# A change to a kernel

A Trainium2 kernel in raw Bass. Each change is traced through the code before it is run; then its result is given, and at the end why.

## The inputs

The reference program's inputs, by name, type and shape:

~~~text
L0_attn_x: float32 [8, 512, 128]
L0_attn_W_in: float32 [128, 1056]
L0_attn_A_log: float32 [32]
L0_attn_dt_bias: float32 [32]
L0_attn_B_norm_bias: float32 [1, 64]
L0_attn_C_norm_bias: float32 [1, 64]
L0_attn_W_out: float32 [256, 128]
L0_ffn_W_r: float32 [128, 128]
L0_ffn_W_k: float32 [128, 128]
L0_ffn_W_v: float32 [128, 128]
L0_ffn_mu_r: float32 [128]
L0_ffn_mu_k: float32 [128]
~~~

## The kernel

This version passes the check below. Parts that the changes do not touch are left out, as marked.

~~~python
from contextlib import ExitStack
import numpy as np
import concourse.bass as bass
from concourse import mybir
F32 = mybir.dt.float32
F32R = mybir.dt.float32r
I32 = mybir.dt.int32
ALU = mybir.AluOpType
ACT = mybir.ActivationFunctionType
AX_X = mybir.AxisListType.X
B, T, D = 8, 512, 128
L = 64
NC_ = T // L
NQ = B // 2
NT = NC_ * NQ
H, P, R, N = 32, 8, 2, 64
DI = H * P
G3 = R + 1
O_BC, O_Z, O_X, O_S = 0, G3 * N, G3 * N + DI, G3 * N + DI + DI * R
NS = 3 * H
WCOLS = O_S + NS
AK = 8
MAX_A = 68.0 / (0.5 * L / 2)
# ... lines 24 to 39 left out
def constants():
    k, m = np.arange(128)[:, None], np.arange(128)[None, :]
    same, kl, ml = k // L == m // L, k % L, m % L
    mid = L // 2 - 1
    mats = {
        "ident": k == m,
        "centring": (k == m) - 1.0 / D,
        "shift": same & (kl == ml + 1),
        "edge": same & (kl == 0) & (ml == L - 1),
        "masks": np.where(m < L, kl < ml, kl == ml),
# ... lines 50 to 54 left out
        "hot": (kl == m) & (m < L),
# ... lines 56 to 59 left out
def build(nc, x, w_in, a_log, dt_bias, bc_bias, w_out, w_r, w_k, w_v, mu, consts, out, force_general=False):
    ctx = ExitStack()
    with ctx:
        def sb(name, *shape, dt=F32):
            return ctx.enter_context(nc.sbuf_tensor(name, list(shape), dt))
# ... lines 65 to 70 left out
        def wait_past(eng, semaphore, value):
            if not isinstance(value, int) or value > 0:
                eng.wait_ge(semaphore, value)
# ... lines 74 to 78 left out
        x_all = sb("x_all", 128, NT, D)
        xnT_all = sb("xnT_all", 128, NT, 128)
        o_all = sb("o_all", 128, NT, D)
        w_sb = sb("w_sb", 128, WCOLS)
        cm = sb("cm", 128, len(CONSTS), 128)
        wo_sb = sb("wo_sb", 128, 2, D)
        wr_sb = sb("wr_sb", 128, D)
        wk_sb = sb("wk_sb", 128, D)
        wv_sb = sb("wv_sb", 128, D)
        mu_sb = sb("mu_sb", 128, 2)
        one_less_mu = sb("one_less_mu", 128, 2)
# ... lines 90 to 114 left out
        one = sb("one", 128, 1)
        def ps(n):
            return ctx.enter_context(nc.psum_tensor(f"bank{n}", [128, 512], F32))
        bank = [ps(n) for n in range(4)]
# ... lines 119 to 122 left out
        yt_ps, o_ps, fk_ps = bank[3][:, 0:DI], bank[3][:, DI:DI + D], bank[3][:, DI + D:DI + D + H]
        p_ps, scores = bank[4][:, 0:DI], pair[:, :, DI:DI + L]
        y_ps, ffn_ps = (bank[6][:, 0:DI], bank[2][:, 0:DI]), bank[7]
        def ffn_bank(name, u):
            late = {5: (7, 7, 0, 1), 6: (5, 2, 0, 7), 7: (4, 5, 6, 3), 8: (4, 5, 6, 2)}
            return bank[late[u]["tkrv".index(name)]] if u in late else ffn_ps
# ... lines 129 to 144 left out
        TURN_BANKS, SCALAR_BANKS, W_BANKS = (0, 1, 4, 5), (2, 3, 7), (6, 0)
# ... lines 146 to 170 left out
        def half(h):
            return slice(64 * h, 64 * h + 64)
# ... lines 173 to 187 left out
        junk_o = sb("junk_o", 128, D)
# ... lines 189 to 192 left out
        x1 = sb("x1", 128, 2, DI * R)
        xg = sb("xg", 128, 2, DI * R)
        bt = sb("bt", 128, 2, 2, 128)
        sg = sb("sg", 128, 2, R, L)
# ... lines 197 to 204 left out
        yk = sb("yk", 128, DI)
        names = ("x_hi x_lo zbc_ps x_ps bc_ready rotated bc_turned rs_now x_silu z_silu sq_done mse_ready rb_ready w_ready "
                 "zec_ready x1_ready xg_ready t_ps t_sb sg_ps sg_ready p_ps p_added st_ready inter_ps y_ps y_ready ysq_done "
                 "yt_ps yt_sb o_ps o_sb st_zero weights").split()
        S = {n: sem(n) for n in names}
        G = {n: sem("g_" + n) for n in ("oh x1k fk_ps fk_sb s1 y_ps yk p_ps st zero own".split())}
        fst = sb("fst", 128, 4 * NQ, 6)
        fag = sb("fag", 128, 4 * NQ, 2)
        fmo = sb("fmo", 128, 4 * NQ)
        frs = sb("frs", 128, 4 * NQ)
# ... lines 215 to 229 stand in the diff
        s_wo = sem("w_out_centred")
        stored = sem("stored")
        fac_v, fac_p = sem("factors_vector"), sem("factors_pool")
        def valid(c):
            return 0 <= c < NC_
        def tiles_in(c):
            return slice(c * NQ, c * NQ + NQ)
        def lo(u):
            return UNITS[u][0]
        def hi(u):
            return UNITS[u][1] if u >= 0 else 0
        def tiles_in(u):
            return slice(lo(u), hi(u))
        def slot(i):
            return i // NQ % 2 * NQ + i % NQ
        def slots(u):
            return slice(slot(lo(u)), slot(hi(u) - 1) + 1)
        def columns(u):
# ... lines 248 to 253 stand in the diff
            return u - 2 if u < NC_ - 1 else NC_ - 3
        def chunk_of(u):
            return lo(u) // NQ
        def column2(i):
            return i // NQ % 2 * 2 * NQ + i % NQ
        def column3(i):
            return column2(i) + NQ
        rounds = []
        for c in range(2, NC_ + 1):
            rounds.append((column2(lo(c - 2)), column2(lo(c - 2)) + (2 * NQ if c >= 4 else NQ), c - 2, c - 4))
        for u2, u3 in ((7, -1), (8, -1), (-1, 5), (-1, 6), (-1, 7), (-1, 8)):
            first, n = (column2(lo(u2)), n_of(u2)) if u2 >= 0 else (column3(lo(u3)), n_of(u3))
# ... lines 266 to 279 left out
        def _(sp_):
            for c in range(NC_):
                for h in range(2):
                    sp_.dma_start(x_all[64 * h:64 * h + 64, NQ * c:NQ * c + NQ, :],
                                  x.rearrange("(q h) (c l) d -> h c l q d", h=2, l=L)[h, c]).then_inc(s_x[c], 16)
            sp_.dma_start(w_sb[:, 0:O_S], w_in[:, 0:O_S]).then_inc(s_wp, 16)
            sp_.dma_start(cm[:, 2:], consts[:, 256:].rearrange("p (n m) -> p n m", m=128)).then_inc(s_c2, 16)
            for dst, src in ((wo_sb[:], w_out.rearrange("(k p) n -> p k n", p=128)), (wr_sb[:], w_r), (wk_sb[:], w_k),
                             (wv_sb[:], w_v), (mu_sb[:], mu), (bcb_sb[:], bc_bias.partition_broadcast(128))):
                sp_.dma_start(dst, src).then_inc(s_w2, 16)
            def rows(h):
                return out.rearrange("(q h) (c l) d -> h c l q d", h=2, l=L)[h]
# ... lines 292 to 296 left out
            for u in range(NC_ - 1, len(UNITS)):
                sp_.wait_ge(C["outv"], hi(u))
                for h in range(2):
                    sp_.dma_start(rows(h)[NC_ - 1][:, lo(u) % NQ:lo(u) % NQ + n_of(u)],
                                  o_all[64 * h:64 * h + 64, tiles_in(u)]).then_inc(stored, 16)
            sp_.wait_ge(stored, 2 * 16 * len(UNITS))
        @block.gpsimd
        def _(pool):
            pool.dma_start(negA[:], a_log.partition_broadcast(128)).then_inc(s_a, 16)
            pool.dma_start(cm[:, 0:2], consts[:, 0:256].rearrange("p (n m) -> p n m", m=128)).then_inc(s_c, 16)
            pool.dma_start(w_sb[:, O_S:], w_in[:, O_S:]).then_inc(s_w, 16)
            pool.dma_start(dtb_sb[:], dt_bias.partition_broadcast(128)).then_inc(s_dtb, 16)
# ... lines 309 to 315 stand in the diff
                nc.gpsimd.tensor_tensor(rs_all[:, k * AK:k * AK + AK], eps_all[:, k * AK:k * AK + AK], halfn[:, 0:AK],
                                        ALU.pow).then_inc(a_rs, 1)
            def lower_part(n, par):
                pool.wait_ge(S["x_hi"], n + 1)
                if not isinstance(n, int) or n >= 2:
                    pool.wait_ge(S["x_ps"], n - 1)
                    pool.wait_ge(S["zbc_ps"], n - 1)
                nc.gpsimd.tensor_tensor(x_lo[:, par], at(xnT_all, n), x_hi[:, par].bitcast(F32),
                                        ALU.subtract).then_inc(S["x_lo"], 1)
            lower_part(0, 0)
            lower_part(1, 1)
            late_t = slice(SPLIT_AT, NT)
# ... lines 328 to 334 left out
            nc.gpsimd.tensor_scalar(wo_mean[:], wo_mean[:], 1.0 / D, None, ALU.mult).then_inc(s_wo, 1)
# ... lines 336 to 339 left out
            def early(n, par):
# ... lines 341 to 343 left out
                nc.gpsimd.tensor_tensor(mse[:], msb[:, par], of_tile(eps_all, n).broadcast_to([128, R]), ALU.add)\
                    .then_inc(S["mse_ready"], 1)
                pool.wait_ge(S["mse_ready"], n + 1)
                nc.gpsimd.tensor_tensor(rb[:, par], mse[:], halfn[:, 0:R], ALU.pow).then_inc(S["rb_ready"], 1)
            def token_factors(n, par):
# ... lines 349 to 353 left out
                nc.gpsimd.tensor_tensor(wx[:, par].rearrange("p a (h r) -> p (a h) r", r=R),
                                        w2_of(n).unsqueeze(2).broadcast_to([128, 2 * H, R]),
                                        rb[:, par].unsqueeze(1).broadcast_to([128, 2 * H, R]),
                                        ALU.mult).then_inc(S["w_ready"], 1)
            def decayed_z(n, q):
                pool.wait_ge(S["z_silu"], n + 1)
                nc.gpsimd.tensor_tensor(zs[:, q].rearrange("p (h e) -> p h e", e=P),
                                        zs[:, q].rearrange("p (h e) -> p h e", e=P),
                                        at(ec_all, n).unsqueeze(2).broadcast_to([128, H, P]),
                                        ALU.mult).then_inc(S["zec_ready"], 1)
            def state(i, q):
                pool.wait_ge(S["p_added"], i + 1)
                pool.wait_ge(S["inter_ps"], i + 1)
                nc.gpsimd.tensor_tensor(st[:, q].rearrange("p (h e) -> p h e", e=P),
                                        sp[:].rearrange("p (h e) -> p h e", e=P),
                                        at(f_all, i).unsqueeze(2).broadcast_to([128, H, P]),
                                        ALU.mult).then_inc(S["st_ready"], 1)
            def factors(u):
                pool.wait_ge(fac_v, FAC_STEPS * (u + 1))
                nc.gpsimd.tensor_tensor(tokc[:, 7, tiles_in(u)], tokc[:, 6, tiles_in(u)], halfn[:, 0:n_of(u)],
                                        ALU.pow).then_inc(fac_p, 1)
            def rstd(k):
                used, n2, n3 = last_use(k)
                pool.wait_ge(C["mom"], k + 1)
                wait_past(pool, C["norm_bias"], used)
                wait_past(pool, C["normed"], n2)
                wait_past(pool, C["res"], n3)
# ... lines 381 to 393 stand in the diff
                for i in range(lo(u), hi(u))[part]:
                    pool.wait_ge(C["res"], i + 1)
                    nc.gpsimd.tensor_scalar(o_all[:, i], o_all[:, i], fnb[:, column3(i):column3(i) + 1], None,
                                            ALU.add).then_inc(C["outv"], 1)
            def ffn(n):
# ... lines 399 to 405 stand in the diff
            def last_ffn():
                rstd(6)
                carry(6)
                factors(7)
                rstd(7)
                factors(8)
                carry(7)
                rstd(8)
                pool_outputs(4, slice(0, 4))
# ... lines 415 to 441 left out
        def _(act):
            act.wait_ge(s_a, 16)
            nc.scalar.activation(negA[:], negA[:], ACT.Exp).then_inc(s2, 1)
            def copy_in(n, par):
# ... lines 446 to 451 left out
                nc.scalar.activation(x_hi[:, par], at(xnT_all, n), ACT.Copy).then_inc(S["x_hi"], 1)
            def evacuate(n):
                act.wait_ge(a_tr, n + 1)
                nc.scalar.activation(xnT_all[:, 4 * n:4 * n + 4], bank[TURN_BANKS[n % 4]][:], ACT.Copy).then_inc(a_ev, 1)
            def tanh_lam(k):
                act.wait_ge(a_scaled, 2 * (k + 1))
                t = slice(k * AK, k * AK + AK)
                nc.scalar.activation(b_all[:, t], s_all[:, t, H:2 * H], ACT.Tanh, scale=0.5).then_inc(a_tanh, 1)
# ... lines 460 to 464 left out
            nc.scalar.activation(w_s[:], bank[6][:, 0:NS], ACT.Copy).then_inc(s_ws, 1)
# ... lines 466 to 470 left out
            for j in range(2):
                act.wait_ge(s_wc, j + 1)
                nc.scalar.activation(w_hi[:, 480 * j:480 * j + 480], bank[W_BANKS[j]][:, 0:480], ACT.Copy).then_inc(s_whi, 1)
# ... lines 474 to 484 left out
            for j in range(2):
                act.wait_ge(p_cum, 1 + j)
                nc.scalar.activation(ec_all[:, 16 * j:16 * j + 16].rearrange("p t h -> p (t h)"), bank[CUM_BANKS[j]][:],
                                     ACT.Exp, scale=flag[:, 0:1]).then_inc(s2, 1)
                nc.scalar.activation(eg_all[:, 16 * j:16 * j + 16].rearrange("p t h -> p (t h)"), bank[CUM_BANKS[j]][:],
                                     ACT.Exp, scale=flag[:, 1:2]).then_inc(s2, 1)
# ... lines 491 to 497 left out
            def cos_sin(j, t, slots=range(4)):
                act.wait_ge(t_turn[j], TURN_STEPS)
                for slot in slots:
                    src, scale, bias = ((turns, -1.0, halfpi[:, 0:1]), (ang_in, -1.0, 0.0), (ang_in, 1.0, 0.0),
                                        (turns, -1.0, halfpi[:, 0:1]))[slot]
                    nc.scalar.activation(cs_all[:, t, slot * H:slot * H + H], src[:, t], ACT.Sin, scale=scale,
                                         bias=bias).then_inc(s2, 1)
            cos_sin(0, slice(0, NQ))
            def squares(n, par):
# ... lines 507 to 511 left out
                for r in range(R):
                    cols = slice(2 * r * N, (2 * r + 1) * N)
                    nc.scalar.activation(junk[:, cols], bank[0][:, cols], ACT.Square,
                                         scale=float(N) ** -0.5, accum_out=msb[:, par, r:r + 1])
                nc.scalar.activation(junk[:, N:2 * N], bank[0][:, N:2 * N], ACT.Square, scale=float(N) ** -0.5,
                                     accum_out=at(csq_all, n)).then_inc(S["sq_done"], 1)
            def rstd_of(n, par):
                nc.scalar.activation(rsn[:, par:par + 1], of_tile(rs_all, n), ACT.Copy).then_inc(S["rs_now"], 1)
            def x_gate(n, par):
                act.wait_ge(S["rs_now"], n + 1)
                act.wait_ge(S["x_ps"], n + 1)
                nc.scalar.activation(x_ps[:], x_ps[:], ACT.Silu, scale=rsn[:, par:par + 1]).then_inc(S["x_silu"], 1)
            def z_gate(n, q):
# ... lines 525 to 527 left out
                nc.scalar.activation(zs[:, q], bank[0][:, O_Z:O_Z + DI], ACT.Silu, scale=rsn[:, q % 2:q % 2 + 1])\
                    .then_inc(S["z_silu"], 1)
            def turned(n, par):
                act.wait_ge(S["t_ps"], n + 1)
                nc.scalar.activation(bt[:, par].rearrange("p g m -> p (g m)"), t_ps, ACT.Copy).then_inc(S["t_sb"], 1)
            def late_yt(i):
                act.wait_ge(S["yt_ps"], i + 1)
                act.wait_ge(S["o_ps"], i)
                nc.scalar.activation(yt[:].rearrange("p k m -> p (k m)"), yt_ps, ACT.Copy).then_inc(S["yt_sb"], 1)
            def late_ysq(i, par):
                act.wait_ge(S["ysq_done"], i)
                act.wait_ge(S["y_ready"], i + 1)
                nc.scalar.activation(junk_y[:], y[:, par], ACT.Square, scale=float(DI) ** -0.5,
                                     accum_out=at(ysq_all, i)).then_inc(S["ysq_done"], 1)
            def late_o(i):
                act.wait_ge(S["o_ps"], i + 1)
                nc.scalar.activation(at(o_all, i), o_ps, ACT.Copy)
                act.wait_ge(S["o_sb"], i)
                nc.scalar.activation(junk_o[:], o_ps, ACT.Square, scale=float(D) ** -0.5,
                                     accum_out=at(osq_all, i)).then_inc(S["o_sb"], 1)
            def empty_ffn_bank(n):
                c, q = divmod(n, NQ)
                if q == 0 and valid(c - 3):
                    k_relu(c - 3)
                if q == 1 and valid(c - 3):
                    gate_r(c - 3)
                if q == 3 and valid(c - 2):
# ... lines 555 to 572 left out
            def normed(u, part=slice(0, NQ)):
                act.wait_ge(C["norm_bias"], round2(u) + 1)
                wait_past(act, C["tr_ps"], ahead(u) + 1)
                for i in range(lo(u), hi(u))[part]:
                    k = column2(i)
                    nc.scalar.activation(xn2[:, slot(i)], x_all[:, i], ACT.Identity, scale=frs[:, k:k + 1],
                                         bias=fnb[:, k:k + 1]).then_inc(C["normed"], 1)
            def gate_r(u):
                act.wait_ge(C["r_ps"], u + 1)
                wait_past(act, C["f"], hi(ahead(u)))
                nc.scalar.activation(th[:, slots(u)].rearrange("p q d -> p (q d)"), ffn_bank("r", u)[:, 0:n_of(u) * D],
                                     ACT.Tanh, scale=0.5).then_inc(C["th"], 1)
# ... lines 585 to 595 stand in the diff
                nc.scalar.activation(ka[:, columns(u)], ffn_bank("k", u)[:, 0:n_of(u) * 128], ACT.Relu)\
                    .then_inc(C["k_relu"], 1)
            def k_square(u):
                act.wait_ge(C["k_relu"], u + 1)
                nc.scalar.activation(ka[:, columns(u)], ka[:, columns(u)], ACT.Square).then_inc(C["k_act"], 1)
            def outputs(u):
                act.wait_ge(C["norm_bias"], round3(u) + 1)
                act.wait_ge(C["outv"], lo(u))
                for i in range(lo(u), hi(u)):
                    act.wait_ge(C["res"], i + 1)
                    nc.scalar.activation(o_all[:, i], o_all[:, i], ACT.Identity,
                                         bias=fnb[:, column3(i):column3(i) + 1]).then_inc(C["outv"], 1)
            def last_ffn():
                late_o(NT - 2)
                normed(6, slice(0, 2))
                late_yt(NT - 1)
                late_ysq(NT - 1, 1)
                normed(6, slice(2, 4))
                late_o(NT - 1)
                k_relu(5)
# ... lines 616 to 618 left out
                normed(7)
                k_relu(6)
                k_square(6)
                turned_x(7)
                normed(8)
                gate_r(6)
                k_relu(7)
# ... lines 626 to 628 left out
                k_relu(8)
# ... lines 630 to 635 left out
            def ffn(n):
                c, q = divmod(n, NQ)
                if q == 0 and valid(c - 3):
                    k_square(c - 3)
                if q == 1 and valid(c - 2):
                    normed(c - 2)
                if q == 2 and valid(c - 4):
                    outputs(c - 4)
            act.wait_ge(S["st_zero"], 2)
            for n in range(-2, NT):
                step(n, n % NQ)
                ffn(n)
                if n < 0:
                    cos_sin(0, slice(NQ, NT // 2), range(2 * n + 4, 2 * n + 6))
                elif 0 < n < NQ:
                    cos_sin(1, slice(NT // 2, NT), ((0, 1), (2,), (3,))[n - 1])
            last_ffn()
        @block.tensor
        def _(pe):
# ... lines 655 to 657 left out
            def turn_x(n):
                pe.wait_ge(s_x[n], 32)
                wait_past(pe, a_ev, n - 3)
                for t in range(4 * n, 4 * n + 4):
                    mm = nc.tensor.transpose(bank[TURN_BANKS[n % 4]][:, (t % 4) * 128:(t % 4) * 128 + 128], x_all[:, t],
                                             c_("ident"))
                mm.then_inc(a_tr, 1)
            def project_scalars(n):
                pe.wait_ge(a_ev, n + 1)
                wait_past(pe, a_scaled, n - 2)
                for t in range(4 * n, 4 * n + 4):
                    mm = nc.tensor.matmul(bank[SCALAR_BANKS[n % 3]][:, (t % 4) * NS:(t % 4) * NS + NS], xnT_all[:, t], w_s[:],
                                          start=True, stop=True)
                mm.then_inc(a_mm, 1)
# ... lines 672 to 685 left out
            def project_bc(n, par):
# ... lines 687 to 689 left out
                for k, (a, b) in enumerate(parts):
                    mm = nc.tensor.matmul(zbc_ps[:, 0:O_X], a[:, par], b[:, 0:O_X], start=(k == 0), stop=(k == 2))
                mm.then_inc(S["zbc_ps"], 1)
            def project_x(n, par):
# ... lines 694 to 696 left out
                for k, (a, b) in enumerate(parts):
                    mm = nc.tensor.matmul(x_ps[:], a[:, par], b[:, O_X:O_S], start=(k == 0), stop=(k == 2))
                mm.then_inc(S["x_ps"], 1)
# ... lines 700 to 743 left out
            def turn(n, q):
# ... lines 745 to 747 left out
                for k in range(2):
                    mm = nc.tensor.transpose(t_ps[:, 128 * k:128 * k + 128],
                                             turned_bc[:, q, k:k + 2].rearrange("p g n -> p (g n)"), c_("ident"))
                mm.then_inc(S["t_ps"], 1)
            def score(n, par, general):
                pe.wait_ge(S["t_sb"], n + 1)
                pe.wait_ge(S["sg_ready"], n)
                if general:
                    wait_past(pe, G["st"], n * L)
                else:
                    wait_past(pe, S["p_ps"], min(n, NT - NQ))
                for crossed in (1, 0):
                    for r in range(R):
                        h = (r + crossed) % 2
                        mm = nc.tensor.matmul(scores[half(h), r], bt[half(r), par, r, half(h)],
                                              bt[half(r), par, 1 - r, half(h)], start=True, stop=True)
                mm.then_inc(S["sg_ps"], 1)
            def rx(buf, r):
                return buf.rearrange("p (h r e) -> p r h e", r=R, e=P)[:, r]
            def new_state(r, q, x):
                for h in range(2):
                    mm = nc.tensor.matmul(p_ps[half(1 - h)], turned_bc[half(h), q, 2 * r], rx(x, r)[half(h)],
                                          start=(r == 0), stop=(r == R - 1))
                return mm
            def from_state(par, state, stop):
                for h in range(2):
                    mm = nc.tensor.matmul(y_ps[par][half(h)], bt[half(1 - h), par, h, half(h)], state[half(1 - h)],
                                          start=True, stop=stop)
                return mm
            def within_chunk(par, a, r, x, start, stop):
                for h in range(2):
                    mm = nc.tensor.matmul(y_ps[par][half(h)], sg[half(h), a, r], rx(x, r)[half(h)], start=start,
                                          stop=stop)
                return mm
            def state_part(n):
                if n >= NQ:
                    pe.wait_ge(S["st_ready"], n - NQ + 1)
                else:
                    pe.wait_ge(S["st_zero"], 2)
# ... lines 787 to 790 left out
            def mix(n, q, par):
                def earlier_tokens(r):
                    within_chunk(par, 0, r, x1[:, par], start=False, stop=False)
                def own_token(r):
                    return within_chunk(par, 1, r, xg[:, par], start=False, stop=(r == R - 1))
                def next_state(r):
                    if carries(n):
                        mm = new_state(r, q, x1[:, par])
                        if r == R - 1:
                            mm.then_inc(S["p_ps"], 1)
                pe.wait_ge(S["inter_ps"], n + 1)
                pe.wait_ge(S["x1_ready"], n + 1)
                pe.wait_ge(S["y_ready"], n)
                pe.wait_ge(S["sg_ready"], n + 1)
                pe.wait_ge(S["p_added"], min(n, NT - NQ))
                earlier_tokens(0)
                next_state(0)
                earlier_tokens(1)
                next_state(1)
                pe.wait_ge(S["xg_ready"], n + 1)
                own_token(0)
                if n + 1 < NT:
                    state_part(n + 1)
                own_token(1).then_inc(S["y_ps"], 1)
            def mix_general(i, q, par):
                def gate():
                    nc.tensor.matmul(scores[:, 1, 0:1], c_("ident"), one[:], start=True, stop=True)
                def token(t):
                    n = i * L + t
# ... lines 820 to 831 left out
                    for r in range(R):
                        mm = new_state(r, q, xk[:])
                    mm.then_inc(G["p_ps"], 1)
# ... lines 835 to 839 left out
                wait_past(pe, G["st"], i * L)
# ... lines 841 to 843 left out
                steps(pe, L, token, first=1 if i == 0 else 0)
                pe.wait_ge(G["yk"], (i + 1) * L)
                for r in range(R):
                    mm = within_chunk(par, 1, r, xg[:, par], start=(r == 0), stop=(r == R - 1))
                mm.then_inc(S["y_ps"], 1)
            def y_turn(i, par):
                pe.wait_ge(S["y_ready"], i + 1)
                pe.wait_ge(S["o_sb"], i)
                for k in range(2):
                    mm = nc.tensor.transpose(yt_ps[:, k * 128:k * 128 + 128], y[:, par, k * 128:k * 128 + 128],
                                             c_("ident"))
                mm.then_inc(S["yt_ps"], 1)
            def y_out(i):
                pe.wait_ge(S["yt_sb"], i + 1)
                if i == 0:
                    pe.wait_ge(s_wo, 4)
# ... lines 860 to 867 stand in the diff
                    pe.wait_ge(S["weights"], 4)
                elif u < 6:
                    pe.wait_ge(C["f"], hi(u - 1))
# ... lines 871 to 903 stand in the diff
                    pe.wait_ge(S["bc_ready"], NT)
                    pe.wait_ge(S["z_silu"], NT)
                elif u == 6:
                    pe.wait_ge(C["th"], 6)
                elif u == 7:
                    pe.wait_ge(S["y_ready"], NT)
                else:
# ... lines 911 to 921 stand in the diff
                    pe.wait_ge(S["xg_ready"], NT)
                elif u == 6:
                    pe.wait_ge(C["k_relu"], 6)
                elif u == 7:
                    pe.wait_ge(S["o_sb"], NT)
                else:
                    pe.wait_ge(C["k_relu"], 7)
                for k, i in enumerate(range(lo(u), hi(u))):
                    mm = nc.tensor.matmul(ffn_bank("v", u)[:, k * D:k * D + D], ka[:, slot(i) * 128:slot(i) * 128 + 128],
# ... lines 931 to 939 stand in the diff
                project_k(6, general)
                project_v(5)
                turn_normed(7)
                project_r(6)
                project_v(6)
                project_k(7, general)
                turn_normed(8)
                project_r(7)
                project_v(7)
                project_k(8, general)
                project_r(8)
                project_v(8)
            def ffn(n, general):
                c, q = divmod(n, NQ)
                if q == 0 and valid(c - 3):
                    project_r(c - 3)
                if q == 1 and valid(c - 3):
                    project_v(c - 3)
                if q == 2 and valid(c - 2):
                    turn_normed(c - 2)
                if q == 3 and valid(c - 2):
                    project_k(c - 2, general)
            def step(n, general):
# ... lines 963 to 971 left out
                if within(n):
                    (mix_general if general else mix)(n, q, par)
                elif not general:
# ... lines 975 to 995 left out
        def _(dve):
            vec = nc.vector
            def first_stats(k):
# ... lines 999 to 1005 left out
                vec.tensor_tensor(mo[:, 1], st8[:, :, 2], st8[:, :, 5], ALU.add).then_inc(a_mo, 1)
# ... lines 1007 to 1009 left out
                vec.scalar_tensor_tensor(out=mo[:, 3], in0=mo[:, 2], scalar=float(D // 4), in1=mo[:, 1], op0=ALU.mult,
                                         op1=ALU.add).then_inc(a_mo, 1)
                dve.wait_ge(a_mo, base + 4)
                vec.tensor_scalar(eps_all[:, k * AK:k * AK + AK], mo[:, 3], 1.0 / D, float(EPS_LN), ALU.mult, ALU.add)\
                    .then_inc(a_mo, 1)
            def scaled(k):
                dve.wait_ge(a_rs, k + 1)
                for n in (2 * k, 2 * k + 1):
                    t = slice(4 * n, 4 * n + 4)
                    dve.wait_ge(a_mm, n + 1)
                    vec.tensor_tensor(s_all[:, t], bank[SCALAR_BANKS[n % 3]][:, 0:4 * NS].rearrange("p (t s) -> p t s", t=4),
                                      rs_all[:, t].unsqueeze(2).broadcast_to([128, 4, NS]), ALU.mult).then_inc(a_scaled, 1)
                t = slice(k * AK, k * AK + AK)
                dve.wait_ge(a_scaled, 2 * k + 2)
                vec.tensor_tensor(dt_all[:, t], s_all[:, t, 0:H], dtb_sb[:].unsqueeze(1).broadcast_to([128, AK, H]),
                                  ALU.add).then_inc(a_dt, 1)
# ... lines 1026 to 1041 left out
            for j in range(2):
                dve.wait_ge(s_whi, j + 1)
                cols = slice(480 * j, 480 * j + 480)
                vec.tensor_tensor(w_lo[:, cols], bank[W_BANKS[j]][:, 0:480], w_hi[:, cols].bitcast(F32), ALU.subtract)\
                    .then_inc(s_split, 1)
            tiles_of = lambda j: slice(16 * j, 16 * j + 16)
            vec.memset(pre3[:, 0:NQ], 0.0).then_inc(t_pre, 1)
            for j in range(2):
                dve.wait_ge(a_exp, 2 * j + 2)
                dt = dt_all[:, tiles_of(j)]
                vec.tensor_scalar(dt, dt, 1e9, 1.0, ALU.min, ALU.add).then_inc(t_min, 1)
            dve.wait_ge(a_tanh, NT // AK)
            vec.tensor_scalar(b_all[:], b_all[:], 0.5, 0.5, ALU.mult, ALU.add).then_inc(t_sig, 1)
            dve.wait_ge(a_rs, NT // AK)
            vec.tensor_scalar(eps_all[:], eps_all[:], EPS_RMS, None, ALU.mult).then_inc(s_eps, 1)
            def step_sizes(j):
# ... lines 1058 to 1061 left out
                vec.tensor_tensor(la_all[:, tiles_of(j)], dt, negA[:].unsqueeze(1).broadcast_to([128, 16, H]),
                                  ALU.mult).then_inc(t_la, 1)
            def thetas(j):
                t = tiles_of(j)
                vec.tensor_reduce(mdt[:, t], dt_all[:, t], AX_X, ALU.add).then_inc(t_mdt, 1)
                dve.wait_ge(t_mdt, 1 + j)
                vec.scalar_tensor_tensor(out=th_all[:, t], in0=s_all[:, t, 2 * H:], scalar=1.0 / H,
                                         in1=mdt[:, t].unsqueeze(2).broadcast_to([128, NT // 2, H]), op0=ALU.mult,
                                         op1=ALU.mult).then_inc(t_th, 1)
                dve.wait_ge(t_th, 1 + j)
                for c in range(max(1, NC_ // 2 * j), NC_ // 2 * (1 + j)):
                    dve.wait_ge(t_pre, c)
                    vec.tensor_tensor(pre3[:, NQ * c:NQ * c + NQ], pre3[:, NQ * c - NQ:NQ * c],
                                      th_all[:, NQ * c - NQ:NQ * c], ALU.add).then_inc(t_pre, 1)
            def first_factors():
                t = slice(0, SPLIT_AT)
# ... lines 1078 to 1081 left out
            def whole_turns(j):
# ... lines 1083 to 1085 left out
                vec.tensor_scalar(tf, bank[ANGLE_BANKS[j]][:], float(1 / (2 * np.pi)), MAGIC, ALU.mult, ALU.add).then_inc(t_turn[j], 1)
# ... lines 1087 to 1089 left out
                vec.scalar_tensor_tensor(out=af, in0=tf, scalar=-TWO_PI_HI, in1=bank[ANGLE_BANKS[j]][:], op0=ALU.mult,
                                         op1=ALU.add).then_inc(t_turn[j], 1)
            def sine_cosine_angles(j):
                tf, af = flat(turns)[:, cols_of(j)], flat(ang)[:, cols_of(j)]
                dve.wait_ge(t_turn[j], 3)
                vec.scalar_tensor_tensor(out=af, in0=tf, scalar=-TWO_PI_LO, in1=af, op0=ALU.mult, op1=ALU.add)\
# ... lines 1096 to 1100 left out
            cols_of = lambda j: slice(512 * j, 512 * j + 512)
# ... lines 1102 to 1109 left out
            vec.tensor_reduce(wo_mean[:], wo_sb[:], AX_X, ALU.add).then_inc(s_wo, 1)
            def token_weights(j):
                t = tiles_of(j)
                dve.wait_ge(s2, S_CUM[j])
                dve.wait_ge(p_next, 1 + j)
                vec.tensor_tensor(w2_all[:, t, 0], bank[NEXT_BANKS[j]][:].rearrange("p (t h) -> p t h", h=H), eg_all[:, t],
                                  ALU.mult).then_inc(S["weights"], 1)
                if j == 1:
                    dve.wait_ge(t_g[1], 1)
                vec.tensor_tensor(w2_all[:, t, 1], g_all[:, t], eg_all[:, t], ALU.mult).then_inc(S["weights"], 1)
# ... lines 1120 to 1131 stand in the diff
            def rotations(n, q):
                dve.wait_ge(S["bc_ready"], n + 1)
                vec.tensor_tensor(rot[:], bc[:].rearrange("p (g a n) -> p g a n", g=G3, a=2).unsqueeze(3)
                                  .broadcast_to([128, G3, 2, 2, H]),
                                  at(cs_all, n).rearrange("p (a j n) -> p a j n", a=2, j=2).unsqueeze(1)
                                  .broadcast_to([128, G3, 2, 2, H]), ALU.mult).then_inc(S["rotated"], 1)
                dve.wait_ge(S["rotated"], n + 1)
                vec.tensor_tensor(turned_bc[:, q].rearrange("p g (j n) -> p g j n", j=2), rot[:, :, 0], rot[:, :, 1],
                                  ALU.add).then_inc(S["bc_turned"], 1)
            def weighted_x(n, par, a):
# ... lines 1142 to 1144 left out
                vec.tensor_tensor((x1, xg)[a][:, par].rearrange("p (a e) -> p a e", e=P),
                                  x_ps[:].rearrange("p (a e) -> p a e", e=P),
                                  wx[:, par, a].unsqueeze(2).broadcast_to([128, H * R, P]),
                                  ALU.mult).then_inc(S[("x1_ready", "xg_ready")[a]], 1)
            def mask(n):
                dve.wait_ge(S["sg_ps"], n + 1)
                vec.tensor_tensor(sg[:], scores.unsqueeze(1).broadcast_to([128, 2, R, L]),
                                  c_("masks").rearrange("p (a m) -> p a m", a=2).unsqueeze(2)
                                  .broadcast_to([128, 2, R, L]), ALU.mult).then_inc(S["sg_ready"], 1)
            def state(i, q):
# ... lines 1155 to 1157 left out
                vec.tensor_tensor(sp[:], p_ps, st[:, q], ALU.add).then_inc(S["p_added"], 1)
            def gated_y(n, q, par, general):
# ... lines 1160 to 1164 left out
                if general:
                    vec.tensor_tensor(yk[:], y_ps[par], yk[:], ALU.add).then_inc(G["own"], 1)
                    dve.wait_ge(G["own"], n + 1)
                vec.tensor_tensor(y[:, par], yk[:] if general else y_ps[par], zs[:, q], ALU.mult).then_inc(S["y_ready"], 1)
            def tokens_general(i, q, par):
# ... lines 1170 to 1172 left out
                def token(t):
                    n = i * L + t
                    hot = cm[:, CONSTS.index("hot"), bass.ds(t, 1) if not isinstance(t, int) else slice(t, t + 1)]
# ... lines 1176 to 1178 left out
                    vec.tensor_scalar(xk[:], x1[:, par], hot, None, ALU.mult).then_inc(G["x1k"], 1)
# ... lines 1180 to 1184 left out
                    vec.tensor_tensor(sk[:].rearrange("p (h e) -> p h e", e=P), st[:, q].rearrange("p (h e) -> p h e", e=P),
                                      fk[:].unsqueeze(2).broadcast_to([128, H, P]), ALU.mult).then_inc(G["s1"], 1)
# ... lines 1187 to 1189 left out
                    vec.scalar_tensor_tensor(out=yk[:], in0=y_ps[par], scalar=hot, in1=yk[:], op0=ALU.mult,
                                             op1=ALU.add).then_inc(G["yk"], 1)
                    dve.wait_ge(G["p_ps"], n + 1)
                    dve.wait_ge(G["s1"], n + 1)
                    vec.tensor_tensor(st[:, q], p_ps, sk[:], ALU.add).then_inc(G["st"], 1)
                steps(dve, L, token, first=1 if isinstance(i, int) and i == 0 else 0)
                dve.wait_ge(G["yk"], (i + 1) * L)
            def factor_terms(u):
# ... lines 1198 to 1200 left out
                vec.scalar_tensor_tensor(out=tokc[:, 1, t], in0=ysq_all[:, t, 0], scalar=EPS_LN, in1=osq_all[:, t, 0],
                                         op0=ALU.mult, op1=ALU.add).then_inc(fac_v, 1)
                vec.tensor_tensor(tokc[:, 2, t], csq_all[:, t, 0], eps_all[:, t], ALU.add).then_inc(fac_v, 1)
                dve.wait_ge(fac_v, FAC_STEPS * u + 2)
                vec.scalar_tensor_tensor(out=tokc[:, 6, t], in0=tokc[:, 2, t], scalar=EPS_LN * EPS_RMS * SCALE2_INV,
                                         in1=tokc[:, 1, t], op0=ALU.mult, op1=ALU.add).then_inc(fac_v, 1)
            def residual(u):
                dve.wait_ge(fac_p, u + 1)
                for i in range(lo(u), hi(u)):
                    vec.scalar_tensor_tensor(out=x_all[:, i], in0=o_all[:, i], scalar=tokc[:, 7, i:i + 1],
                                             in1=x_all[:, i], op0=ALU.mult, op1=ALU.add).then_inc(C["x1"], 1)
            def stats2(u):
                for i in range(lo(u), hi(u)):
                    dve.wait_ge(C["x1"], i + 1)
                    vec.bn_stats(fst[:, column2(i)], x_all[:, i]).then_inc(C["stats"], 1)
            def moments(k):
                used, n2, n3 = last_use(k)
                wait_past(dve, C["norm_bias"], used)
                wait_past(dve, C["pow"], used)
                wait_past(dve, C["stats"], hi(rounds[k][2]))
                wait_past(dve, C["stats3"], hi(rounds[k][3]))
                t = slice(rounds[k][0], rounds[k][1])
                for j in range(t.start, t.stop):
                    vec.bn_aggr(fag[:, j], fst[:, j]).then_inc(C["agg"], 1)
                dve.wait_ge(C["agg"], aggregated(k))
                vec.tensor_scalar(fmo[:, t], fag[:, t, 1], EPS_LN, None, ALU.add).then_inc(C["mom"], 1)
            def norm_biases(k):
                used, n2, n3 = last_use(k)
                dve.wait_ge(C["pow"], k + 1)
                wait_past(dve, C["normed"], n2)
                wait_past(dve, C["outv"], n3)
# ... lines 1232 to 1237 stand in the diff
                wait_past(dve, C["res"], hi(ahead(u)))
                for k, i in enumerate(range(lo(u), hi(u))):
                    vec.scalar_tensor_tensor(out=ff[:, slot(i)], in0=th[:, slot(i)], scalar=1.0,
                                             in1=ffn_bank("v", u)[:, k * D:k * D + D],
                                             op0=ALU.add, op1=ALU.mult).then_inc(C["f"], 1)
            def stats3(u):
                for i in range(lo(u), hi(u)):
                    dve.wait_ge(C["f"], i + 1)
                    vec.bn_stats(fst[:, column3(i)], ff[:, slot(i)]).then_inc(C["stats3"], 1)
            def last_residual(u):
                dve.wait_ge(C["pow"], round3(u) + 1)
                dve.wait_ge(C["x1"], hi(u))
                for i in range(lo(u), hi(u)):
                    vec.scalar_tensor_tensor(out=o_all[:, i], in0=ff[:, slot(i)], scalar=frs[:, column3(i):column3(i) + 1],
                                             in1=x_all[:, i], op0=ALU.mult, op1=ALU.add).then_inc(C["res"], 1)
            def ffn(n):
                c, q = divmod(n, NQ)
                if q == 0 and valid(c - 2):
                    moments(c - 2)
                if q == 1 and valid(c - 2):
                    norm_biases(c - 2)
                if q == 1 and valid(c - 4):
                    last_residual(c - 4)
                if q == 2 and valid(c - 1):
                    factor_terms(c - 1)
                if q == 2 and valid(c - 3):
# ... lines 1264 to 1268 left out
            def last_ffn(general):
                stats2(6)
                moments(6)
                factor_terms(7)
                if general:
                    tokens_general(NT - 1, NQ - 1, 1)
                gated_y(NT - 1, NQ - 1, 1, general)
                norm_biases(6)
                residual(7)
                stats2(7)
                moments(7)
# ... lines 1280 to 1285 stand in the diff
                gated_v(5)
# ... lines 1287 to 1294 stand in the diff
                gated_v(7)
                stats3(7)
                moments(11)
                gated_v(8)
                stats3(8)
                moments(12)
                norm_biases(10)
                last_residual(6)
                norm_biases(11)
                last_residual(7)
                norm_biases(12)
                last_residual(8)
            def step(n, q, general):
# ... lines 1308 to 1311 left out
                    if not general and carries(n - 1):
                        state(n - 1, (q - 1) % NQ)
                if within(n):
                    mask(n)
                ffn(n)
                if within(n + 1):
                    weighted_x(n + 1, (q + 1) % 2, 0)
                if within(n + 2) and not (isinstance(n, int) and n == -2):
                    biased(n + 2)
                if within(n + 1):
# ... lines 1322 to 1327 stand in the diff
                dve.wait_ge(s2, CS_FIRST)
                step(-2, NQ - 2, general)
                whole_turns(1)
                step(-1, NQ - 1, general)
                token_weights(1)
                step(0, 0, general)
                sine_cosine_angles(1)
                step(1, 1, general)
                dve.wait_ge(s2, CS_HALF)
                step(2, 2, general)
# ... lines 1338 to 1345 left out
            dve.wait_ge(S["st_zero"], 2)
# ... lines 1347 to 1351 left out
def kernel(L0_attn_x, L0_attn_W_in, L0_attn_A_log, L0_attn_dt_bias, L0_attn_B_norm_bias, L0_attn_C_norm_bias,
# ... lines 1353 to 1374 left out
    out = nc.dram_tensor("out", (B, T, D), F32, kind="ExternalOutput").ap()
# ... lines 1376 to 1378 left out
~~~

## The check

Each version is built for the chip and then run in the instruction-level simulator with its race detector on. The run must end, and the outputs must be finite and agree with the reference within bounds. A version can fail by a data race, a semaphore race, a deadlock, NaN or inf, wrong values, a read of memory that it has not written, or a refusal by the build. The simulator fills memory that was never written with NaN and refuses most reads of bytes that still belong to an earlier tile.

## Change 1, to the kernel above

~~~diff
--- before.py
+++ after.py
@@ -215,15 +215,13 @@
         fnb = sb("fnb", 128, 4 * NQ)
         wo_mean = sb("wo_mean", 128, 2)
         xn2 = flat(dt_all).rearrange("p (q d) -> p q d", d=D)
-        curT = sb("curT", 128, 2 * B, L)
-        prevT = sb("prevT", 128, 2 * B, L)
-        w_cur = sb("w_cur", 128, 2, D)
-        w_prev = sb("w_prev", 128, 2, D)
+        mixed = [sb(f"mixed_{n}", 128, 2 * B, L) for n in "kr"]
+        shifted = sb("shifted", 128, 2 * B, L + 1)
         ka = sb("ka", 128, 2 * B * L)
         th = sb("th", 128, 2 * NQ, D)
         wv_half = sb("wv_half", 128, D)
         ff = sb("ff", 128, 2 * NQ, D)
-        cnames = ("x1 stats agg mom pow norm_bias normed tr_ps tr_sb carried shifted k_ps k_relu k_act r_ps th "
+        cnames = ("x1 stats agg mom pow norm_bias normed tr_ps tr_sb carried mixed k_ps k_relu k_act r_ps th "
                   "v_ps f stats3 res outv").split()
         C = {n: sem("c_" + n) for n in cnames}
         s_mix = sem("mixing_weights")
@@ -248,6 +246,10 @@
             return slice(slots(u).start * 128, slots(u).stop * 128)
         def sequences(u):
             return slice(2 * slots(u).start, 2 * slots(u).stop)
+        def within_chunk_of(m, u):
+            return slice(m * B + 2 * (lo(u) % NQ), m * B + 2 * (lo(u) % NQ + n_of(u)))
+        def turned_ps(u):
+            return ffn_bank("t", u)[:, 0:n_of(u) * 128].rearrange("p (b l) -> p b l", l=L)
         def n_of(u):
             return hi(u) - lo(u)
         def ahead(u):
@@ -309,7 +311,7 @@
             nc.gpsimd.memset(halfn[:], -0.5).then_inc(s_ones, 1)
             nc.gpsimd.memset(one[:], 1.0).then_inc(s_ones, 1)
             nc.gpsimd.memset(st[:], 0.0).then_inc(S["st_zero"], 1)
-            nc.gpsimd.memset(curT[:], 0.0).then_inc(S["st_zero"], 1)
+            nc.gpsimd.memset(shifted[:], 0.0).then_inc(S["st_zero"], 1)
             pool.wait_ge(s_ones, 2)
             for k in range(NT // AK):
                 pool.wait_ge(a_mo, (k + 1) * FIRST_MOM)
@@ -381,13 +383,9 @@
                 t = slice(rounds[k][0], rounds[k][1])
                 nc.gpsimd.tensor_tensor(frs[:, t], fmo[:, t], halfn[:, 0:t.stop - t.start], ALU.pow).then_inc(C["pow"], 1)
             def carry(c):
-                if c == 0:
-                    pool.wait_ge(S["st_zero"], 2)
-                pool.wait_ge(C["tr_sb"], c)
-                wait_past(pool, C["r_ps"], c - 1)
-                to, of = c % 2 * B, (c + 1) % 2 * B
-                nc.gpsimd.tensor_tensor(prevT[:, to:to + B, 0:1], curT[:, of:of + B, L - 1:L],
-                                        one[:].unsqueeze(1).broadcast_to([128, B, 1]), ALU.mult).then_inc(C["carried"], 1)
+                pool.wait_ge(C["mixed"], 2 * c)
+                nc.gpsimd.tensor_tensor(shifted[:, :, 0:1], shifted[:, :, L:L + 1],
+                                        one[:].unsqueeze(1).broadcast_to([128, 2 * B, 1]), ALU.mult).then_inc(C["carried"], 1)
             def pool_outputs(u, part):
                 pool.wait_ge(C["norm_bias"], round3(u) + 1)
                 pool.wait_ge(C["outv"], lo(u) + part.start)
@@ -399,7 +397,7 @@
                 c, q = divmod(n, NQ)
                 if q == 0 and valid(c - 2):
                     rstd(c - 2)
-                if q == 1 and valid(c - 2):
+                if q == 1 and valid(c - 2) and c > 2:
                     carry(c - 2)
                 if q == 2 and valid(c - 1):
                     factors(c - 1)
@@ -585,11 +583,11 @@
             def turned_x(u):
                 act.wait_ge(C["tr_ps"], u + 1)
                 wait_past(act, C["carried"], chunk_of(u))
-                wait_past(act, C["r_ps"], ahead(u) + 1)
-                b = sequences(u)
-                x_t = ffn_bank("t", u)[:, 0:n_of(u) * 128].rearrange("p (b l) -> p b l", l=L)
-                nc.scalar.activation(curT[:, b], x_t, ACT.Copy).then_inc(C["tr_sb"], 1)
-                nc.scalar.activation(prevT[:, b, 1:], x_t[:, :, 0:L - 1], ACT.Copy).then_inc(C["shifted"], 1)
+                if u == 0:
+                    act.wait_ge(s_mix, 1)
+                for m in range(2):
+                    nc.scalar.activation(shifted[:, within_chunk_of(m, u), 1:], turned_ps(u), ACT.Identity,
+                                         scale=one_less_mu[:, 1 - m:2 - m]).then_inc(C["tr_sb"], 1)
             def k_relu(u):
                 act.wait_ge(C["k_ps"], u + 1)
                 wait_past(act, C["v_ps"], ahead(u) + 1)
@@ -860,8 +858,7 @@
                 for k in range(2):
                     mm = nc.tensor.matmul(o_ps, yt[:, k], wo_sb[:, k], start=(k == 0), stop=(k == 1))
                 mm.then_inc(S["o_ps"], 1)
-            cur = curT[:].rearrange("p b l -> p (b l)")
-            prev = prevT[:].rearrange("p b l -> p (b l)")
+            mixed_k, mixed_r = (m[:].rearrange("p b l -> p (b l)") for m in mixed)
             def turn_normed(u):
                 pe.wait_ge(C["normed"], hi(u))
                 if u == 0:
@@ -871,33 +868,23 @@
                 elif u < 8:
                     pe.wait_ge(S["sg_ready"], NT)
                 else:
-                    pe.wait_ge(C["shifted"], 8)
+                    pe.wait_ge(C["mixed"], 16)
                 for k, i in enumerate(range(lo(u), hi(u))):
                     mm = nc.tensor.transpose(ffn_bank("t", u)[:, k * 128:k * 128 + 128], xn2[:, slot(i)], c_("ident"))
                 mm.then_inc(C["tr_ps"], 1)
-            def project_k(u, general, part=(0, 1)):
-                pe.wait_ge(C["tr_sb"], u + 1)
-                if u == 0:
-                    pe.wait_ge(s_mix, 6)
-                elif u == 6:
+            def project_k(u, general):
+                pe.wait_ge(C["mixed"], 2 * u + (2 if u < 6 else 1))
+                if u == 6:
                     pe.wait_ge(S["t_sb"], NT)
                     pe.wait_ge(S["y_ready"], NT)
                 elif u == 7:
-                    pe.wait_ge(C["shifted"], 7)
+                    pe.wait_ge(C["mixed"], 14)
                 elif u == 8:
                     pe.wait_ge(C["k_relu"], 8)
-                k_ps = ffn_bank("k", u)[:, 0:n_of(u) * 128]
-                if 0 in part:
-                    pe.wait_ge(C["shifted"], u + 1)
-                    nc.tensor.matmul(k_ps, w_cur[:, 0], cur[:, columns(u)], start=True, stop=False)
-                if 1 in part:
-                    pe.wait_ge(C["carried"], chunk_of(u) + 1)
-                    nc.tensor.matmul(k_ps, w_prev[:, 0], prev[:, columns(u)], start=False, stop=True)\
-                        .then_inc(C["k_ps"], 1)
+                nc.tensor.matmul(ffn_bank("k", u)[:, 0:n_of(u) * 128], wk_sb[:], mixed_k[:, columns(u)], start=True,
+                                 stop=True).then_inc(C["k_ps"], 1)
             def project_r(u):
-                pe.wait_ge(C["tr_sb"], u + 1)
-                pe.wait_ge(C["shifted"], u + 1)
-                pe.wait_ge(C["carried"], chunk_of(u) + 1)
+                pe.wait_ge(C["mixed"], 2 * u + 2)
                 if u < 5:
                     pe.wait_ge(C["k_relu"], u + 1)
                 elif u == 5:
@@ -911,11 +898,12 @@
                     pe.wait_ge(C["th"], 8)
                 for k, i in enumerate(range(lo(u), hi(u))):
                     r_ps, at_i = ffn_bank("r", u)[:, k * D:k * D + D], slice(slot(i) * 128, slot(i) * 128 + 128)
-                    nc.tensor.matmul(r_ps, cur[:, at_i], w_cur[:, 1], start=True, stop=False)
-                    mm = nc.tensor.matmul(r_ps, prev[:, at_i], w_prev[:, 1], start=False, stop=True)
+                    mm = nc.tensor.matmul(r_ps, mixed_r[:, at_i], wr_sb[:], start=True, stop=True)
                 mm.then_inc(C["r_ps"], 1)
             def project_v(u):
                 pe.wait_ge(C["k_act"], u + 1)
+                if u == 0:
+                    pe.wait_ge(s_mix, 2)
                 if u < 5:
                     pe.wait_ge(C["th"], u + 1)
                 elif u == 5:
@@ -931,9 +919,8 @@
                                           wv_half[:], start=True, stop=True)
                 mm.then_inc(C["v_ps"], 1)
             def last_ffn(general):
-                project_k(5, general, (0,))
                 y_turn(NT - 1, 1)
-                project_k(5, general, (1,))
+                project_k(5, general)
                 y_out(NT - 1)
                 turn_normed(6)
                 project_r(5)
@@ -1120,12 +1107,7 @@
             def mixing_weights():
                 dve.wait_ge(s_w2, 16 * 6)
                 vec.tensor_scalar(one_less_mu[:], mu_sb[:], -1.0, 1.0, ALU.mult, ALU.add).then_inc(s_mix, 1)
-                for n, (w_, m) in enumerate(((wk_sb, 1), (wr_sb, 0))):
-                    vec.tensor_scalar(w_cur[:, n], w_[:], mu_sb[:, m:m + 1], None, ALU.mult).then_inc(s_mix, 1)
                 vec.tensor_scalar(wv_half[:], wv_sb[:], 0.5, None, ALU.mult).then_inc(s_mix, 1)
-                dve.wait_ge(s_mix, 1)
-                for n, (w_, m) in enumerate(((wk_sb, 1), (wr_sb, 0))):
-                    vec.tensor_scalar(w_prev[:, n], w_[:], one_less_mu[:, m:m + 1], None, ALU.mult).then_inc(s_mix, 1)
             def biased(n):
                 dve.wait_ge(S["zbc_ps"], n + 1)
                 vec.tensor_tensor(bc[:], zbc_ps[:, 0:G3 * N], bcb_sb[:], ALU.mult).then_inc(S["bc_ready"], 1)
@@ -1232,6 +1214,13 @@
                 t = slice(rounds[k][0], rounds[k][1])
                 vec.scalar_tensor_tensor(out=fnb[:, t], in0=fag[:, t, 0], scalar=-1.0, in1=frs[:, t], op0=ALU.mult,
                                          op1=ALU.mult).then_inc(C["norm_bias"], 1)
+            def mix(u):
+                dve.wait_ge(C["tr_sb"], 2 * u + 2)
+                for m, used in enumerate(("k_ps", "r_ps")):
+                    wait_past(dve, C[used], ahead(u) + 1)
+                    vec.scalar_tensor_tensor(out=mixed[m][:, sequences(u)], in0=turned_ps(u), scalar=mu_sb[:, 1 - m:2 - m],
+                                             in1=shifted[:, within_chunk_of(m, u), 0:L], op0=ALU.mult,
+                                             op1=ALU.add).then_inc(C["mixed"], 1)
             def gated_v(u):
                 dve.wait_ge(C["th"], u + 1)
                 dve.wait_ge(C["v_ps"], u + 1)
@@ -1280,6 +1269,7 @@
                 last_residual(4)
                 factor_terms(8)
                 norm_biases(7)
+                mix(6)
                 residual(8)
                 stats2(8)
                 moments(8)
@@ -1287,8 +1277,10 @@
                 norm_biases(8)
                 stats3(5)
                 moments(9)
+                mix(7)
                 gated_v(6)
                 norm_biases(9)
+                mix(8)
                 last_residual(5)
                 stats3(6)
                 moments(10)
@@ -1322,6 +1314,8 @@
                     weighted_x(n + 1, (q + 1) % 2, 1)
                 if within(n + 2):
                     rotations(n + 2, (q + 2) % NQ)
+                if q == NQ - 1 and valid(n // NQ - 2):
+                    mix(n // NQ - 2)
             biased(0)
             def tiles(general):
                 token_weights(0)
~~~

### Trace

1. Hunks in order.
 - SBUF: `curT`, `prevT`, `w_cur`, `w_prev` go. Two `mixed` buffers [128,16,64] and `shifted` [128,16,65] come. Semaphore `shifted` becomes `mixed`.
 - Helpers `within_chunk_of` and `turned_ps` are added.
 - Pool: the memset target becomes `shifted`; `carry` is rewritten and starts at chunk 1.
 - ACT: `turned_x` writes two scaled copies.
 - PE: `turn_normed`, `project_k`, `project_r`, `project_v` get new waits and operands; the last `project_k(5)` is no longer split.
 - DVE: `mixing_weights` makes two results instead of six; `mix(u)` is added, in `step` and three times in `last_ffn`.

2. Space and operands. Removed: 4096+4096+1024+1024 = 10240 bytes per partition. Added: 2×4096+4160 = 12352. Growth is 2112 bytes; the total cannot be formed. `turned_ps(u)` is [128, 2n, 64], matching the output `1:` of 65 columns and the input `0:L`. ACT and DVE may both read PSUM, and `mix` has one PSUM tensor, one SBUF tensor and a [128,1] scalar. The Pool multiply stays in SBUF: [128,16,1] by `one` broadcast. All are legal.

3. Arithmetic. For m=0 (k), `mix` uses `mu_sb[:, 1:2]` and `turned_x` uses `one_less_mu[:, 1:2]`; for m=1, column 0. The old code paired `(wk_sb, 1), (wr_sb, 0)`. Features lie on partitions after the transpose, so scaling the input rows equals scaling the weight rows. Column l of the `0:L` view is the scaled token l-1. The values match.

4. Can `shifted`, with no parity copy, be overwritten too early? `carry(c)` has `pool.wait_ge(C["mixed"], 2 * c)`, so chunk c-1 has been read by both mixes. `turned_x(u)` has `wait_past(act, C["carried"], chunk_of(u))`. With carry(0) gone, carry(c) leaves the count at c. Chunk 1: mixed 2, carried 1, ACT writes. Chunk 5: mixed 10, carried 5. Units 7 and 8: both wait for carried 7, which needs mixed 14, the end of unit 6; their sequence ranges within a chunk are disjoint. Column 0 reaches DVE through carried, then ACT, then `tr_sb`. Chunk 0 reads zeros: ACT and DVE both wait for `st_zero` 2. Closed.

5. Can `mixed` be overwritten before a matmul has read it? `wait_past(dve, C[used], ahead(u) + 1)`: unit 6 waits for k_ps 5 and r_ps 5, units 7 and 8 for 6, meaning unit 5, which held the same slots. That covers both buffers.

6. First reads of constants. `one_less_mu` is the first `s_mix` increment and ACT waits for 1. `wv_half` is the second; `project_v(0)` waits for 2, the new total. Both come from DVE in order. `wk_sb` and `wr_sb` are now read by PE straight from the DMA. DVE passes `dve.wait_ge(s_w2, 16 * 6)` in `mixing_weights`; its later `mixed` increments carry that order to PE, provided `mixing_weights` is issued before `mix(0)`. Its call is left out, but ACT's `s_mix` wait enforces that at unit 0: `mix(0)` needs `tr_sb` 2, which needs `s_mix` 1.

7. PSUM banks. The Trainium skill's PSUM page says two engines on one bank and quadrant collide, reads included. DVE starts only at `tr_sb` 2u+2, after both ACT reads. For u<6, k may reuse bank 7 and waits for mixed 2u+2. Unit 6 has t in bank 5 and k in bank 2, so mixed 13 (only the k mix) is enough for `project_k(6)`; `project_r(6)` waits for 14. k of unit 7 goes into bank 5 and waits for mixed 14 and 15. t of unit 8 goes into bank 4 after mixed 16, so unit 7's two DVE reads have ended. k of unit 8 waits for mixed 17 and k_relu 8. No overlap is left.

8. Does any old count on `tr_sb` remain, which now rises by two? The printed waits on it are the one in `mix`; the others were removed with their hunks. Each of `tr_sb` and `mixed` has one incrementing engine.

9. Deadlock in the steady loop. `mix(0)` is issued at n=11, `mix(3)` at n=23, `mix(5)` at n=31; n=3 and n=-1 give invalid units. Pool's carry(1) comes at n=13, after `mix(0)`. PE's `project_k` could hang if it stood before a projection that DVE's `biased(n + 2)` needs. PE's step order is left out. `project_k(5)`, which `ffn(31)` would issue, stands in PE's `last_ffn` beside `y_turn(NT - 1)`, suggesting PE's ffn runs a step late; the fast path then has its projections ahead. In the general path, transposes placed behind `mix_general` could meet DVE's `mix` in a cycle; the deciding lines are left out.

10. Deadlock in the tail. `project_k(5)` needs mixed 12, issued at DVE step 31 before `last_ffn`. `gated_y(31)` precedes mix(6), so `y_turn` and `y_out` can finish, then `turn_normed(6)`. Pool does carry(6) on mixed 12, then factors(7), rstd(7), factors(8) (`factor_terms(8)` and `moments(7)` precede mix(6)), then carry(7) on mixed 14, then rstd(8), whose `moments(8)` follows mix(6) without needing carry(7). `gated_v(5)` needs `project_v(5)`, behind `project_k(6)`, met by mixed 13. mix(7) needs `turned_x(7)`: normed(7) rests on `norm_biases(7)`, ahead of mix(6), and k_relu(6) on `project_k(6)`. `gated_v(6)` needs `project_r(6)` (mixed 14) and gate_r(6), behind normed(8), which rests on `norm_biases(8)`, already ahead. mix(8) needs `turn_normed(8)` at mixed 16, given by mix(7). The exact place of `turned_x(8)` on ACT is left out; no printed wait closes a cycle.

11. Weighing. No printed line shows a fault. The riskiest new access is ACT's overwrite of single-buffered `shifted`, closed by `pool.wait_ge(C["mixed"], 2 * c)` together with the wait on `carried`. The remaining doubt is the engine order in unprinted steps, which could turn DVE's new blocking wait into a hang. The forecast is a pass.

Verdict before the run: it passes the check (chance of passing: 77 in 100).

### Result

The version passed the check. It also gave the right result on a Trainium2 chip.

## Why change 1 passed

A near version failed with a data race:

~~~text
PsumBankConflict: PSUM bank conflict (core 0): DVE READ(bank7) and the earlier Activation READ(bank7) both use PSUM bank 7, partitions 0-31, and nothing orders them: the earlier instruction is Activation instruction #195 and engine DVE is only synchronized with Activation instructions through #194.
Prior Instruction I-1708 : ACT Activation out=[dt.float32@shifted_set+521:[[1040, 128], [65, 8], [1, 64]]] in=[dt.float32@bank7_set:[[512, 128], [1, 512]], 0, dt.float32@one_less_mu_set:[[2, 128], [1, 1]], 0] func=ActivationFunctionType.Identity  update:S[c_tr_sb]++1
[cut]
~~~

From that version to this one:

~~~diff
--- before.py
+++ after.py
@@ -1216,6 +1216,6 @@
                                          op1=ALU.mult).then_inc(C["norm_bias"], 1)
             def mix(u):
+                dve.wait_ge(C["tr_sb"], 2 * u + 2)
                 for m, used in enumerate(("k_ps", "r_ps")):
-                    dve.wait_ge(C["tr_sb"], 2 * u + 1 + m)
                     wait_past(dve, C[used], ahead(u) + 1)
                     vec.scalar_tensor_tensor(out=mixed[m][:, sequences(u)], in0=turned_ps(u), scalar=mu_sb[:, 1 - m:2 - m],
~~~

The place where the near version broke is the PSUM bank that holds `turned_ps(u)`. ACT reads it twice in `turned_x`, once for each `m`, and DVE reads it twice in `mix`. The line that keeps this right is `dve.wait_ge(C["tr_sb"], 2 * u + 2)`, placed before the loop. `tr_sb` rises by two per unit, so both ACT reads have ended before DVE's first read.

The near version waited inside the loop for `2 * u + 1 + m`. Its `m = 0` DVE read needed only the first ACT copy. The message fits unit 0, though units 0 to 5 all have `turned_ps(u)` in bank 7: the prior ACT instruction writes `shifted` at +521, which is 8·65+1, and takes column 0 of `one_less_mu`. That is the `m = 1` copy. DVE was synchronized through #194 but not #195, and both instructions read bank 7, partitions 0-31. The DVE instruction is likely `mix(0)` at `m = 0`; the message does not give its id.

The data did not conflict: the two are reads, and `m = 0` touches a different part of `shifted`. The rule is about banks. It comes from the message and agrees with the Trainium skill's PSUM page, which counts a ScalarE read with a VectorE read of one bank and quadrant as a collision. The near version on a chip: not run.

The trace in hindsight. The forecast was right. Step 7 decided it: "DVE starts only at `tr_sb` 2u+2, after both ACT reads", with the rule that reads against reads collide. Step 11 ranked the overwrite of `shifted` as the riskiest access, though the near version's run shows the bank read to be the place that broke. Step 2 could not form the space total; the build accepted it. Step 9 rested on left-out PE order and a guess that its ffn runs a step late, and step 10 on the left-out place of `turned_x(8)`. The pass settles that the runs made did not hang. Whether those runs included the general path of step 9 is not stated.

To carry over. When a change adds a second engine that reads a PSUM bank already read several times by another, check that its wait counts all of the other engine's reads of that bank, not only the one whose SBUF result it uses.
